# A change to a kernel

A Trainium2 kernel in raw Bass. Each change is traced through the code before it is run; then its result is given, and at the end why.

## The inputs

From the reference program:

~~~python
kernel_name = 'mk_gnn_ffn_d1_gnn_r8_70b83b'
~~~

The reference program's inputs, by name, type and shape:

~~~text
x: float32 [6250, 256]
src: int32 [106250]
dst: int32 [106250]
L0_gnn_W1: float32 [256, 512]
L0_gnn_b1: float32 [512]
L0_gnn_W2: float32 [512, 256]
L0_gnn_b2: float32 [256]
L0_ffn_router_w: float32 [8, 256]
L0_ffn_w1: float32 [8, 682, 256]
L0_ffn_w2: float32 [8, 256, 682]
L0_ffn_w3: float32 [8, 682, 256]
~~~

## The kernel

This version passes the check below. Parts that the changes do not touch are left out, as marked.

~~~python
import concourse.bass as bass
from concourse import mybir
from contextlib import ExitStack
RMAX = bass.bass_isa.ReduceOp.max
P = 128
N, C, H, E = 6250, 256, 682, 8
GH = 512
NT = (N + P - 1) // P
ROWS = NT * P
DUMP = ROWS
ALLR = ROWS + P
EDGES = 106250
GT = 8
EG = (EDGES + P * GT - 1) // (P * GT)
ET = EG * GT
QT = 4
NCOPY = 4
TG = 7
NG = NT // TG
FT = (2 * ROWS + E * (P - 1)) // P
MT = FT + 1
TAB = (E - 1) * ROWS + MT * P
HC = 341
KC = 6
KH = 114
W13 = 2 * 4 * HC
W2C = KC * C
W2B = E * W13
WCOLS = W2B + E * W2C
WCH = WCOLS // EG
SY, SX, SW, SH = 64.0, 64.0, 64.0, 4.0
EPS = 1e-5
assert NT == TG * NG and WCH * EG == WCOLS and EG % 2 == 0 and FT % 2 == 1 and NG == 7
def gnn_moe(nc, x, srcT, dstT, src_rows, gw1t, gb1t, gw2, gb2, rwt, wall, out):
    f32, f16, bf16 = mybir.dt.float32, mybir.dt.float16, mybir.dt.bfloat16
    i32, u32 = mybir.dt.int32, mybir.dt.uint32
    ALU, ACT, AX = mybir.AluOpType, mybir.ActivationFunctionType, mybir.AxisListType
    ds = bass.ds
    Offset = bass.IndirectOffsetOnAxis
    dram = lambda name, shape, dt: nc.dram_tensor(name, shape, dt).ap()
    agg = [dram(f"agg{r}", (ALLR, C), f32) for r in range(NCOPY)]
    yhl = dram("yhl", (ALLR, 2 * C), f16)
    xhat_d = dram("xhat_d", (ALLR, C), f32)
    srow_d = dram("srow_d", (2, ET * P), f16)
    table = dram("table", (TAB, 2), i32)
    tiled = lambda t: t.rearrange("(t p) c -> p t c", p=P)
    x_t, out_t, yhl_t, xhat_t = tiled(x), tiled(out), tiled(yhl), tiled(xhat_d)
    agg_t = [tiled(a) for a in agg]
    with ExitStack() as ctx:
        sb = lambda name, shape, dt: ctx.enter_context(nc.sbuf_tensor(name, shape, dt))
        sem = lambda name: ctx.enter_context(nc.semaphore(name))
        WH = sb("WH", [P, WCOLS], f16)
        WL = sb("WL", [P, WCOLS], f16)
# ... lines 54 to 66 left out
        iota_f = sb("iota_f", [P, P], f32)
        iota_h = sb("iota_h", [P, P], f16)
        pcol_i = sb("pcol_i", [P, 1], i32)
        pcol = sb("pcol", [P, 1], f32)
        ident = sb("ident", [P, P], f32)
        before = sb("before", [P, P], f16)
        ones_h = sb("ones_h", [P, P], f16)
        ones_r = sb("ones_r", [1, P], f32)
        mix = sb("mix", [2, P], f16)
        pow_i = sb("pow_i", [P, 1], i32)
        pow_b = sb("pow_b", [P, 1], bf16)
# ... lines 78 to 95 left out
        ROOM = 11520
        room = sb("room", [P, ROOM], f32)
        cur = [0]
        def take(words, dt, pattern=None, **sizes):
            v = room[:, cur[0]:cur[0] + words]
            cur[0] += words
            assert cur[0] <= ROOM, cur[0]
            if dt != f32:
                v = v.bitcast(dt)
            return v.rearrange(pattern, **sizes) if pattern else v
        ybuf = take(2 * GT * C, f16, "p (s k c) -> p s k c", s=2, k=GT)
        obuf = take(2 * GT * C, f32, "p (s k c) -> p s k c", s=2, k=GT)
        srow = take(GT * P, f16, "p (s n) -> p s n", s=2)
        wstage = take(2 * WCH, f32, "p (s n) -> p s n", s=2)
        eqb = take(QT * P, bf16, "p (q n) -> p q n", q=2)
        oneh = take(GT * P // 2, bf16, "p (k n) -> p k n", k=GT)
        msel = take(QT * P, f16, "p (q n) -> p q n", q=2)
        isdup = take(GT, f32)
        away = take(GT, f32)
        eidx = take(2 * GT, i32, "p (s k) -> p s k", s=2)
        gidx_b = take(1, i32)
        gw_a = room[:, 2 * GT * C:2 * GT * C + 8 * C].rearrange("p (j c) -> p j c", c=C)
        cur[0] = 0
        hsum = take(2 * TG * C, f32, "p (s t c) -> p s t c", s=2, t=TG)
        xres = take(2 * TG * C, f32, "p (s t c) -> p s t c", s=2, t=TG)
        xhat = take(TG * C, f32, "p (t c) -> p t c", t=TG)
        hT = take(2 * C, f32, "p (s k n) -> p s k n", s=2, k=2)
        xT = take(2 * C, f32, "p (s k n) -> p s k n", s=2, k=2)
        cur[0] = 0
        xg = take(2 * C, f32, "p (s c) -> p s c", s=2)
        xTh = take(C // 2, f16, "p (k n) -> p k n", k=2)
        xTl = take(C // 2, f16, "p (k n) -> p k n", k=2)
        sg = take(2 * HC, f32, "p (s n) -> p s n", s=2)
        hb = take(KC * KH, f32)
        hTh = take(KC * P // 2, f16, "p (j n) -> p j n", j=KC)
        hTl = take(KC * P // 2, f16, "p (j n) -> p j n", j=KC)
        yg = take(C, f32)
        slots = take(2 * MT, i32, "p (i w) -> p i w", w=2)
        slotsf = slots.bitcast(f32)
        bst = sb("bst", [P, TG, 6], f32)
        mv = sb("mv", [P, TG, 2], f32)
        rstd = sb("rstd", [P, TG], f32)
        mx = sb("mx", [P, TG, 8], f32)
        mxi = sb("mxi", [P, TG, 8], u32)
        sel = sb("sel", [P, 2, TG], f32)
        dif = sb("dif", [P, TG, 8], f32)
        exs = sb("exs", [P, TG, 8], f32)
        prb = sb("prb", [P, 4, TG], f32)
        oneh_e = sb("oneh_e", [P, 2, TG, E], f32)
        picked = sb("picked", [P, TG, E], f16)
        rank = sb("rank", [P, TG, E], f32)
        prod = sb("prod", [P, 2, TG, E], f32)
# ... lines 148 to 157 left out
        jump = sb("jump", [P, E], f32)
        tnum_i = sb("tnum_i", [P, MT], i32)
        tnum = sb("tnum", [P, MT], f32)
        past = sb("past", [P, MT], f32)
        acc_e = sb("acc_e", [P, MT], f32)
        acc_r = sb("acc_r", [P, MT], f32)
        meta = sb("meta", [P, 3, MT], i32)
        gidx = sb("gidx", [P, 2], i32)
        sidx = sb("sidx", [P, 1], i32)
        ps = ctx.enter_context(nc.psum_tensor("ps", [P, 8, 512], f32))
# ... lines 168 to 222 left out
        s_meta = sem("s_meta")
        s_slot = [sem(f"s_slot{s}") for s in range(2)]
        s_cp = sem("s_cp")
        s_xg = [sem(f"s_xg{s}") for s in range(2)]
        p_x = sem("p_x")
        a_x = sem("a_x")
        d_x = sem("d_x")
        p_h = sem("p_h")
        a_s = sem("a_s")
        d_h = sem("d_h")
# ... lines 233 to 239 left out
        ZW = 2560
        INIT_ALL = 16 * ((NCOPY - 1) * (ALLR // P * C // ZW) + 3 + 1 + 1 + 1 + 2 * NG)
        def part(v, i, n=1):
            return v[:, i:i + n] if isinstance(i, int) else v[:, ds(i, n)]
        def apart(eng):
            eng.nop(nofuse=True)
        def later(value):
            return not isinstance(value, int) or value > 0
        def turns(eng, body, count):
            body(0)
            with eng.Fori(1, count) as turn:
                body(turn)
        class Chain:
            def __init__(self, eng, s):
                self.eng, self.s, self.n, self.turn, self.start, self.steps = eng, s, 0, 0, 0, 0
            def __call__(self, ins):
                ins.then_inc(self.s, 1)
                self.n += 1
                self.eng.wait_ge(self.s, self.turn * self.steps + self.n)
                if self.steps:
                    apart(self.eng)
            def enter(self, turn, steps):
                if not self.steps:
                    self.start = self.n
                self.turn, self.steps, self.n = turn, steps, self.start
            def leave(self, count):
                assert self.n - self.start == self.steps, self.n - self.start
                self.n, self.turn, self.steps = self.start + count * self.steps, 0, 0
        @block.sync
        def _(sp):
# ... lines 270 to 285 left out
            for t in (agg[0], xhat_d, out):
                sp.dma_start(t[DUMP:ALLR, :], zeros[:, 0:C]).then_inc(s_init, 16)
            sp.dma_start(yhl[DUMP:ALLR, :], zeros[:, 0:C].bitcast(f16)).then_inc(s_init, 16)
            sp.wait_ge(s_tab, 1)
            sp.dma_start(table.rearrange("(p t) w -> p t w", p=P), tab_init).then_inc(s_init, 16)
# ... lines 291 to 300 left out
            def group_loads(g, s):
                win = sp.value_load(part(win_i[0:1, :], g), min_val=0, max_val=N - 1)
                sp.dma_start(srow[0:2, s, :], part(srow_d, g * GT * P, GT * P)).then_inc(s_row[s], 16)
                with sp.If(wide == 0):
                    for k in range(GT):
                        sp.dma_start(ybuf[16 * k:16 * k + 16, s, 0, :],
                                     yhl[ds(win + 16 * k, 16), :]).then_inc(s_win[s], 16)
                sp.dma_start(wstage[:, s, :], wall[g] if isinstance(g, int)
                             else wall[ds(g, 1), :, :].rearrange("a p n -> p (a n)")).then_inc(s_wst[s], 16)
            for g in range(2):
                group_loads(g, g)
# ... lines 312 to 322 left out
            def sum_loads(g, s):
                a, b = (agg_t[0][:, g * TG:(g + 1) * TG], x_t[:, g * TG:(g + 1) * TG]) if isinstance(g, int) \
                    else (agg_t[0][:, ds(g * TG, TG)], x_t[:, ds(g * TG, TG)])
                sp.dma_start(hsum[:, s, :, :], a).then_inc(s_h0[s], 16)
                sp.dma_start(xres[:, s, :, :], b).then_inc(s_xr[s], 16)
            def sum_loads_behind(g, s, turn):
                sp.wait_ge(s_ht, g * TG + TG)
                apart(sp)
                sp.wait_ge(s_xn, g * TG + TG)
                apart(sp)
                sp.wait_ge(s_st[s], turn * 16 + 16)
                apart(sp)
                sum_loads(g + 2, s)
            sum_loads(0, 0)
            sum_loads(1, 1)
            with sp.Fori(0, 2) as it:
                for s in range(2):
                    sum_loads_behind(it * 2 + s, s, it)
            sum_loads_behind(4, 0, 2)
            sp.wait_ge(s_meta, 1)
            sp.wait_ge(s_scat, 16 * 2 * NT)
            for s in range(2):
                sp.wait_ge(s_st[s], 16 * ((NG + 1 - s) // 2))
            sp.wait_ge(s_sth, 16 * NG)
            def slot_loads(it):
                for s in range(2):
                    i = it * 2 + s
                    row = sp.value_load(meta[0:1, 0, ds(i, 1)], min_val=0, max_val=TAB - P)
                    if later(it * 16):
                        sp.wait_ge(s_slot[s], it * 16)
                    apart(sp)
                    sp.dma_start(slots[:, ds(i, 1), :],
                                 table[ds(row, P), :].rearrange("(a p) w -> p a w", p=P)).then_inc(s_slot[s], 16)
            turns(sp, slot_loads, MT // 2)
        @block.gpsimd
        def _(pool):
            chain = Chain(pool, s_pool)
            chain(pool.memset(zeros, 0.0))
            chain(pool.iota(tab_init, pattern=[[1, TAB // P], [0, 2]], base=0, channel_multiplier=TAB // P))
            chain(pool.memset(tab_init[:, :, 1:2], 0))
            pool.sem_inc(s_zero, 1)
            chain(pool.iota(iota_i[:, :], pattern=[[1, P]], base=0, channel_multiplier=0))
            chain(pool.iota(pcol_i[:, :], pattern=[[0, 1]], base=0, channel_multiplier=1))
            chain(pool.iota(tnum_i[:, :], pattern=[[1, MT]], base=0, channel_multiplier=0))
            chain(pool.iota(pow_i[:, :], pattern=[[0, 1]], base=127 + 63, channel_multiplier=-1))
            chain(pool.memset(ident[:, :], 0.0))
            chain(pool.affine_select(out=ident[:, :], in_=ident[:, :], compare_op=ALU.not_equal, fill=1.0,
                                     base=0, pattern=[[-1, P]], channel_multiplier=1))
            chain(pool.memset(ones_h[:, :], 1.0))
            chain(pool.affine_select(out=before[:, :], in_=ones_h[:, :], compare_op=ALU.is_gt, fill=0.0,
                                     base=0, pattern=[[1, P]], channel_multiplier=-1))
            chain(pool.memset(ones_r[:, :], 1.0))
            chain(pool.memset(mix[:, :], 1.0))
            chain(pool.memset(mix[0:1, :], 64.0))
            pool.sem_inc(s_const, 1)
# ... lines 378 to 383 left out
            def edge_groups(it):
                for s in range(2):
                    g = it * 2 + s
                    with pool.If(wide == 1):
                        if later(g * 4):
                            pool.wait_ge(s_ob, g * 4)
                        for k in range(GT):
                            if later((it * GT + k) * 16):
                                pool.wait_ge(s_win[s], (it * GT + k) * 16)
                            pool.tensor_copy(gidx_b, dst_i[:, ds(g * GT + k, 1)]).then_inc(s_wcp, 1)
                            pool.wait_ge(s_wcp, g * GT + k + 1)
                            apart(pool)
# ... lines 396 to 399 left out
                    for k in range(GT):
# ... lines 401 to 406 left out
                        pool.indirect_dma_start(agg[r][:, :], Offset(ap=eidx[:, s, k:k + 1], axis=0),
                                                obuf[:, s, k, :], None, bounds_check=ALLR - 1, oob_is_err=True,
                                                compute_op=ALU.add).then_inc(s_add[r], 16)
                        if k == NCOPY - 1:
# ... lines 411 to 414 left out
            def add_copy(g, s, turn, r):
                if r == 1:
                    pool.wait_ge(s_h0[s], turn * 16 + 16)
                else:
                    pool.wait_ge(s_h3[s], turn * (16 * (NCOPY - 1)) + 16 * (r - 1))
                apart(pool)
                a = agg_t[r][:, g * TG:(g + 1) * TG] if isinstance(g, int) else agg_t[r][:, ds(g * TG, TG)]
                pool.dma_start(hsum[:, s, :, :], a, accum_op=ALU.add).then_inc(s_h3[s], 16)
            def scatter_group(g, adds):
                pool.wait_ge(s_pos, g + 1)
                apart(pool)
                for t in range(TG):
                    for k in range(2):
                        pool.indirect_dma_start(table[:, :], Offset(ap=place_i[:, k, t:t + 1], axis=0),
                                                load_[:, t, k, :], None).then_inc(s_scat, 16)
                    if adds and t in (1, 3, 5):
                        add_copy(*adds, 1 + (t - 1) // 2)
# ... lines 432 to 439 left out
            scatter_group(6, None)
            def fetch(i, s, seen, done, copies):
                pool.wait_ge(s_slot[s], seen)
                if later(done):
                    pool.wait_ge(p_x, done)
                pool.tensor_copy(gidx[:, s:s + 1], slots[:, i, 0:1] if isinstance(i, int)
                                 else slots[:, ds(i, 1), 0]).then_inc(s_cp, 1)
                pool.wait_ge(s_cp, copies)
                apart(pool)
                pool.indirect_dma_start(xg[:, s, :], None, xhat_d[:, :],
                                        Offset(ap=gidx[:, s:s + 1], axis=0)).then_inc(s_xg[s], 16)
            def add_out(i, copies):
                if later(i * 16):
                    pool.wait_ge(s_acc, i * 16)
                pool.tensor_copy(sidx[:, :], slots[:, i, 0:1] if isinstance(i, int)
                                 else slots[:, ds(i, 1), 0]).then_inc(s_cp, 1)
                pool.wait_ge(s_cp, copies)
                pool.wait_ge(d_y, i + 1)
                apart(pool)
                pool.indirect_dma_start(out[:, :], Offset(ap=sidx[:, :], axis=0), yg, None,
                                        bounds_check=ALLR - 1, oob_is_err=True,
                                        compute_op=ALU.add).then_inc(s_acc, 16)
            pool.wait_ge(s_sth, 16 * NG)
            for s in range(2):
                pool.wait_ge(s_st[s], 16 * ((NG + 1 - s) // 2))
            fetch(0, 0, 16, 0, 1)
            fetch(1, 1, 16, 0, 2)
            def tiles(it):
                for o in range(2):
                    i = it * 2 + 1 + o
                    fetch(i + 1, o, (it + 2) * 16 if o else (it + 2) * 16, i, it * 4 + 2 * o + 3)
                    add_out(i - 1, it * 4 + 2 * o + 4)
            turns(pool, tiles, FT // 2)
            add_out(FT - 1, 2 * FT + 1)
            pool.wait_ge(s_acc, 16 * FT)
        @block.tensor
        def _(pe):
            mm = nc.tensor.matmul
            pe.wait_ge(s_gw, 80)
            pe.wait_ge(s_const, 1)
            for k in range(2):
                for j in range(4):
                    mm(ps[:, k, 0:C], gw_a[:, j, k * P:(k + 1) * P], gw_a[:, 4 + j, :], start=j == 0, stop=j == 3)
            for j in range(4):
                mm(ps[0:1, 2, 0:C], b1col[:, j:j + 1], gw_a[:, 4 + j, :], start=j == 0, stop=False)
            mm(ps[0:1, 2, 0:C], ones_r[0:1, 0:1], b2row[:, :], start=False, stop=True).then_inc(s_w12, 1)
            pe.wait_ge(s_w12c, 1)
            pe.wait_ge(s_edges, 1)
            wide = pe.value_load(wide_i[0:1, 0:1], min_val=0, max_val=1)
            def edge_groups(it):
                for s in range(2):
                    g = it * 2 + s
                    pe.wait_ge(s_row[s], it * 16 + 16)
                    if later(g * 2):
                        pe.wait_ge(s_eq, g * 2)
                    for q in range(2):
                        mm(ps[:, q, :], mix[:, :], srow[0:2, s, q * QT * P:(q + 1) * QT * P],
                           start=True, stop=True).then_inc(s_bc, 1)
                    pe.wait_ge(s_one, g + 1)
                    if later(g):
                        pe.wait_ge(s_idx, g)
                    for q in range(2):
                        pe.wait_ge(s_eq, g * 2 + q + 1)
                        for k in range(QT):
                            e = eqb[:, q, k * P:(k + 1) * P]
                            mm(ps[:, 6, q * QT + k:q * QT + k + 1], e, pow_b[:, :], start=True, stop=True)
                        for k in range(QT):
                            e = eqb[:, q, k * P:(k + 1) * P]
                            last = mm(ps[:, 2 + q, k * P:(k + 1) * P], oneh[:, q * QT + k, :], e,
                                      start=True, stop=True)
                        last.then_inc(s_sel, 1)
                    pe.wait_ge(s_win[s], it * (16 * GT) + 16 * GT)
                    for j in range(GT // 2):
# ... lines 513 to 516 left out
                        for k in (2 * j, 2 * j + 1):
                            rows = ybuf[:, s, 0, :] if k == 0 else ybuf[:, s, ds(wide * k, 1), :]
                            m = msel[:, k // QT, (k % QT) * P:(k % QT + 1) * P]
                            for h in range(2):
                                y = rows[:, h * C:(h + 1) * C] if k == 0 else \
                                    rows[:, :, h * C:(h + 1) * C].rearrange("p a c -> p (a c)")
                                last = mm(ps[:, 4 + j % 2, (k % 2) * C:(k % 2 + 1) * C], m, y,
                                          start=h == 0, stop=h == 1)
                        last.then_inc(s_o, 1)
            turns(pe, edge_groups, EG // 2)
            def node_group(g, s, turn):
                pe.wait_ge(s_h3[s], turn * (16 * (NCOPY - 1)) + 16 * (NCOPY - 1))
                if later(g * TG):
                    pe.wait_ge(s_htc, g * TG)
                if later(g * TG):
                    pe.wait_ge(s_x2, g * TG)
                def turn_sum(t):
                    if t >= 2:
                        pe.wait_ge(s_htc, g * TG + t - 1)
                    for k in range(2):
                        last = nc.tensor.transpose(ps[:, t % 2, k * P:(k + 1) * P],
                                                   hsum[:, s, t, k * P:(k + 1) * P], ident[:, :])
                    last.then_inc(s_ht, 1)
                turn_sum(0)
                for t in range(TG):
                    if t + 1 < TG:
                        turn_sum(t + 1)
                    if t >= 2:
                        pe.wait_ge(s_x2, g * TG + t - 1)
                    pe.wait_ge(s_htc, g * TG + t + 1)
                    z = ps[:, 2 + t % 2, 0:C]
                    for k in range(2):
                        mm(z, hT[:, t % 2, k, :], w12[:, k, :], start=k == 0, stop=False)
                    mm(z, ones_r[:, :], b12[:, :], start=False, stop=True).then_inc(s_z, 1)
                def turn_x(t):
                    if t >= 2:
                        pe.wait_ge(s_xtc, g * TG + t - 1)
                    pe.wait_ge(s_xn, g * TG + t + 1)
                    for k in range(2):
                        last = nc.tensor.transpose(ps[:, 4 + t % 2, k * P:(k + 1) * P],
                                                   xhat[:, t, k * P:(k + 1) * P], ident[:, :])
                    last.then_inc(s_xt, 1)
                if later(g * TG):
                    pe.wait_ge(s_xtc, g * TG)
                if later(g):
                    pe.wait_ge(s_mx, g)
                turn_x(0)
                for t in range(TG):
                    if t + 1 < TG:
                        turn_x(t + 1)
                    pe.wait_ge(s_xtc, g * TG + t + 1)
                    for k in range(2):
                        last = mm(ps[:, 6, t * E:(t + 1) * E], xT[:, t % 2, k, :], rw_sb[:, k, :],
                                  start=k == 0, stop=k == 1)
                    last.then_inc(s_lg, 1)
                pe.wait_ge(s_pk, g + 1)
                if later(g):
                    pe.wait_ge(s_pos, g)
                flat = picked[:, :, :].rearrange("p t e -> p (t e)")
                mm(ps[:, 7, 0:TG * E], before[:, :], flat, start=True, stop=False, skip_group_check=True)
                for d in range(1, TG):
                    mm(ps[:, 7, d * E:TG * E], ones_h[:, :], flat[:, 0:(TG - d) * E], start=False,
                       stop=d == TG - 1, skip_group_check=True)
                for t in range(TG):
                    last = mm(ps[:, 7, 64:64 + E], ones_h[:, :], picked[:, t, :], start=t == 0, stop=t == TG - 1)
                last.then_inc(s_rk, 1)
            def node_groups(it):
                for s in range(2):
                    node_group(it * 2 + s, s, it)
            turns(pe, node_groups, 3)
            node_group(6, 0, 3)
            def turn_tile(i, s, seen):
                pe.wait_ge(s_xg[s], seen)
                if later(i):
                    pe.wait_ge(d_x, i)
                for k in range(2):
                    last = nc.tensor.transpose(ps[:, 6, k * P:(k + 1) * P], xg[:, s, k * P:(k + 1) * P], ident[:, :])
                last.then_inc(p_x, 1)
            def hidden(i, halves, col, first):
                for c in halves:
                    if not first:
                        pe.wait_ge(d_h, i * 2 - 1 + c)
                    for k, (xp, wp) in enumerate(((xTh, WH), (xTh, WL), (xTl, WH))):
                        for kk in range(2):
                            for m in range(2):
                                o = kk * 4 * HC + c * 2 * HC + m * HC
                                last = mm(ps[:, 2 * c + m, 0:HC], xp[:, kk, :], wp[:, ds(col + o, HC)],
                                          start=k == 0 and kk == 0, stop=k == 2 and kk == 1)
                    last.then_inc(p_h, 1)
            def turn_h(i):
                pe.wait_ge(d_h, i * 2 + 2)
                if later(i * 2):
                    pe.wait_ge(d_t, i * 2)
                for j in range(KC):
                    last = nc.tensor.transpose(ps[0:KH, 4 + j // 3, (j % 3) * P:(j % 3 + 1) * P],
                                               hb[:, j * KH:(j + 1) * KH], ident[:, :])
                    if j % 3 == 2:
                        last.then_inc(p_t, 1)
            def output(i, col):
                pe.wait_ge(d_t, i * 2 + 2)
                if later(i):
                    pe.wait_ge(d_y, i)
                for j in range(KC):
                    for n, (hp, wp) in enumerate(((hTh, WH), (hTh, WL), (hTl, WH))):
                        last = mm(ps[:, 7, 0:C], hp[0:KH, j, :], wp[0:KH, ds(col + j * C, C)],
                                  start=j == 0 and n == 0, stop=j == KC - 1 and n == 2)
                last.then_inc(p_y, 1)
            def column(row, i):
                v = meta[0:1, row, i:i + 1] if isinstance(i, int) else meta[0:1, row, ds(i, 1)]
                return pe.value_load(v, min_val=0 if row == 1 else W2B,
                                     max_val=(E - 1) * W13 if row == 1 else W2B + (E - 1) * W2C)
            pe.wait_ge(s_meta, 1)
            turn_tile(0, 0, 16)
            pe.wait_ge(d_x, 1)
            hidden(0, (0, 1), column(1, 0), True)
            turn_tile(1, 1, 16)
            def tiles(it):
                for o in range(2):
                    i = it * 2 + 1 + o
                    pe.wait_ge(d_x, i + 1)
                    w13 = column(1, i)
                    hidden(i, (0,), w13, False)
                    turn_h(i - 1)
                    hidden(i, (1,), w13, False)
                    output(i - 1, column(2, i - 1))
                    turn_tile(i + 1, o, it * 16 + 32)
            turns(pe, tiles, FT // 2)
            turn_h(FT - 1)
            output(FT - 1, column(2, FT - 1))
        @block.scalar
        def _(act):
            copy = lambda o, i, scale=1.0: nc.scalar.activation(o, i, ACT.Copy, scale=scale)
            act.wait_ge(s_w12, 1)
            copy(w12[:, :, :], ps[:, 0:2, 0:C])
            copy(b12[:, :], ps[0:1, 2, 0:C]).then_inc(s_w12c, 1)
            def roots(n):
                act.wait_ge(s_var, n)
                nc.scalar.activation(rstd[:, :], mv[:, :, 1], ACT.Sqrt).then_inc(s_sd, 1)
            with act.Fori(0, NG) as g:
                roots(g + 1)
                act.wait_ge(s_yn, g + 1)
                copy(y_all[:, ds(g * TG, TG), 0:C], x_all[:, ds(g * TG, TG), :], SY).then_inc(s_yh, 1)
            act.wait_ge(s_init, INIT_ALL)
            def edge_groups(it):
                for s in range(2):
                    g = it * 2 + s
                    for q in range(2):
                        act.wait_ge(s_sel, g * 2 + q + 1)
                        copy(msel[:, q, :], ps[:, 2 + q, :]).then_inc(s_selc, 1)
                    if later(g):
                        act.wait_ge(s_free, g)
                    for j in range(GT // 2):
                        act.wait_ge(s_o, g * 4 + j + 1)
                        copy(obuf[:, s, 2 * j:2 * j + 2, :], ps[:, 4 + j % 2, :].rearrange("p (k c) -> p k c", k=2),
                             1.0 / SY).then_inc(s_ob, 1)
                    act.wait_ge(s_wst[s], it * 16 + 16)
                    copy(WH[:, ds(g * WCH, WCH)], wstage[:, s, :], SW).then_inc(s_wh, 1)
            turns(act, edge_groups, EG // 2)
            def node_group(g, s):
                for t in range(TG):
                    act.wait_ge(s_ht, g * TG + t + 1)
                    if later(g * TG + (t - 1 if t >= 2 else 0)):
                        act.wait_ge(s_z, g * TG + (t - 1 if t >= 2 else 0))
                    copy(hT[:, t % 2, :, :], ps[:, t % 2, 0:C].rearrange("p (k n) -> p k n", k=2)).then_inc(s_htc, 1)
                act.wait_ge(s_x2, g * TG + TG)
                o = out_t[:, g * TG:(g + 1) * TG] if isinstance(g, int) else out_t[:, ds(g * TG, TG)]
                act.dma_start(o, xres[:, s, :, :]).then_inc(s_st[s], 16)
                roots(g + NG + 1)
                for t in range(TG):
                    act.wait_ge(s_xt, g * TG + t + 1)
                    if later(g * TG + (t - 1 if t >= 2 else 0)):
                        act.wait_ge(s_lg, g * TG + (t - 1 if t >= 2 else 0))
                    copy(xT[:, t % 2, :, :], ps[:, 4 + t % 2, 0:C].rearrange("p (k n) -> p k n", k=2)).then_inc(s_xtc, 1)
                o = xhat_t[:, g * TG:(g + 1) * TG] if isinstance(g, int) else xhat_t[:, ds(g * TG, TG)]
                act.dma_start(o, xhat).then_inc(s_sth, 16)
                act.wait_ge(s_mx, g + 1)
                nc.scalar.activation(exs[:, :, :], dif[:, :, :], ACT.Exp).then_inc(s_ex, 1)
            def node_groups(it):
                for s in range(2):
                    node_group(it * 2 + s, s)
            turns(act, node_groups, 3)
            node_group(6, 0)
            def high_x(i):
                act.wait_ge(p_x, i + 1)
                copy(xTh, ps[:, 6, 0:C].rearrange("p (k n) -> p k n", k=2), SX).then_inc(a_x, 1)
            def high_h(i):
                for c in range(2):
                    act.wait_ge(p_t, i * 2 + c + 1)
                    if c == 0:
                        if later(i):
                            act.wait_ge(p_y, i)
                    copy(hTh[0:KH, 3 * c:3 * c + 3, :],
                         ps[0:KH, 4 + c, 0:3 * P].rearrange("p (j n) -> p j n", j=3)).then_inc(a_t, 1)
            def silu(i, c, first=False):
                act.wait_ge(p_h, i * 2 + c + 1)
                if not first:
                    act.wait_ge(d_h, i * 2 - 1 + c)
                nc.scalar.activation(sg[:, c, :], ps[:, 2 * c, 0:HC], ACT.Silu,
                                     scale=1.0 / (SX * SW)).then_inc(a_s, 1)
            high_x(0)
            silu(0, 0, True)
            silu(0, 1, True)
            high_x(1)
            def tiles(it):
                for o in range(2):
                    i = it * 2 + 1 + o
                    silu(i, 0)
                    high_h(i - 1)
                    silu(i, 1)
                    high_x(i + 1)
            turns(act, tiles, FT // 2)
            high_h(FT - 1)
        @block.vector
        def _(dve):
            v = nc.vector
            chain = Chain(dve, s_dve)
            cp = v.tensor_copy
            dve.wait_ge(s_zero, 1)
            t0 = tab_init[:, :, 0]
            chain(v.tensor_scalar(t0, t0, P - 1, None, ALU.bitwise_and))
            v.tensor_scalar(t0, t0, DUMP, None, ALU.add).then_inc(s_tab, 1)
            dve.wait_ge(s_in, 48)
            chain(v.tensor_scalar(srow_s, srow_i, 6, None, ALU.logical_shift_right))
            chain(cp(srow_h[:, 0, :], srow_s))
            chain(v.tensor_scalar(srow_s, srow_i, 63, None, ALU.bitwise_and))
            cp(srow_h[:, 1, :], srow_s).then_inc(s_srow, 1)
            chain(cp(loc_f[:, :], dst_i[:, :]))
            grouped = loc_f[:, :].rearrange("p (g k) -> p g k", k=GT)
            v.tensor_reduce(ext[:, 0, :], grouped, AX.X, ALU.max)
            chain(v.tensor_reduce(ext[:, 1, :], grouped, AX.X, ALU.min))
# ... lines 747 to 771 left out
            def norms(src, n):
                for t in range(TG):
                    last = v.bn_stats(bst[:, t, :], src(t))
                chain(last)
                for t in range(TG):
                    last = v.bn_aggr(mv[:, t, :], bst[:, t, :])
                chain(last)
                v.tensor_scalar(mv[:, :, 1], mv[:, :, 1], EPS, None, ALU.add).then_inc(s_var, 1)
                dve.wait_ge(s_sd, n)
                chain(v.reciprocal(rstd[:, :], rstd[:, :]))
            def normed(out_, in_, t):
                return v.tensor_scalar(out_, in_, mv[:, t, 0:1], rstd[:, t:t + 1], ALU.subtract, ALU.mult)
            dve.wait_ge(s_x, 16 * NG)
            with dve.Fori(0, NG) as g:
                chain.enter(g, 3)
                tile = lambda t: x_all[:, ds(g * TG + t, 1), :].rearrange("p a c -> p (a c)")
                norms(tile, g + 1)
                for t in range(TG):
                    last = normed(tile(t), tile(t), t)
                last.then_inc(s_yn, 1)
                dve.wait_ge(s_yh, g + 1)
                v.scalar_tensor_tensor(y_all[:, ds(g * TG, TG), C:2 * C], x_all[:, ds(g * TG, TG), :], SY,
                                       y_all[:, ds(g * TG, TG), 0:C], ALU.mult, ALU.subtract).then_inc(s_yl, 1)
                chain.leave(NG)
            dve.wait_ge(s_init, INIT_ALL)
            def edge_groups(it):
                chain.enter(it, 2 * 3)
                for s in range(2):
# ... lines 800 to 802 left out
                    v.tensor_tensor(oneh, iota_h[:, :].unsqueeze(1).broadcast_to([P, GT, P]),
                                    loc_f[:, ds(g * GT, GT)].unsqueeze(2).broadcast_to([P, GT, P]),
                                    ALU.is_equal).then_inc(s_one, 1)
                    for q in range(2):
                        dve.wait_ge(s_bc, g * 2 + q + 1)
                        v.tensor_tensor(eqb[:, q, :].rearrange("p (k n) -> p k n", k=QT),
                                        ps[:, q, :].rearrange("p (k n) -> p k n", k=QT),
                                        src_f[:, ds(g * GT + q * QT, QT)].unsqueeze(2).broadcast_to([P, QT, P]),
                                        ALU.is_equal).then_inc(s_eq, 1)
                    if later(g):
# ... lines 813 to 816 left out
                    v.tensor_scalar(isdup, ps[:, 6, 0:GT], thr[:, 0:1], None, ALU.is_gt)
                    chain(v.tensor_scalar(away, src_f[:, ds(g * GT, GT)], -1.0, dumpcol[:, 0:1], ALU.mult, ALU.add))
                    chain(v.tensor_tensor(away, away, isdup, ALU.mult))
                    chain(v.tensor_tensor(away, away, src_f[:, ds(g * GT, GT)], ALU.add))
                    cp(eidx[:, s, :], away).then_inc(s_idx, 1)
                    dve.wait_ge(s_wh, g + 1)
                    v.scalar_tensor_tensor(WL[:, ds(g * WCH, WCH)], wstage[:, s, :], SW, WH[:, ds(g * WCH, WCH)],
                                           ALU.mult, ALU.subtract).then_inc(s_wl, 1)
            turns(dve, edge_groups, EG // 2)
            chain.leave(EG // 2)
            def over(col):
                return col.unsqueeze(2).broadcast_to([P, TG, E])
            def node_group(g, s, turn):
                dve.wait_ge(s_xr[s], turn * 16 + 16)
                for t in range(TG):
                    dve.wait_ge(s_z, g * TG + t + 1)
                    v.tensor_tensor(xres[:, s, t, :], ps[:, 2 + t % 2, 0:C], xres[:, s, t, :],
                                    ALU.add).then_inc(s_x2, 1)
                dve.wait_ge(s_x2, g * TG + TG)
                norms(lambda t: xres[:, s, t, :], g + NG + 1)
                if later(g * 16):
                    dve.wait_ge(s_sth, g * 16)
                if later(g * TG):
                    dve.wait_ge(s_xt, g * TG)
                for t in range(TG):
                    normed(xhat[:, t, :], xres[:, s, t, :], t).then_inc(s_xn, 1)
                dve.wait_ge(s_lg, g * TG + TG)
                apart(dve)
                logits = lambda t: ps[:, 6, t * E:(t + 1) * E]
                for t in range(TG):
                    last = v.max(mx[:, t, :], logits(t))
                chain(last)
                for t in range(TG):
                    last = v.max_index(mxi[:, t, :], mx[:, t, :], logits(t))
                chain(last)
                v.tensor_tensor(dif[:, :, :], mx[:, :, :], over(mx[:, :, 0]), ALU.subtract).then_inc(s_mx, 1)
                chain(cp(sel[:, :, :], mxi[:, :, 0:2].rearrange("p t k -> p k t")))
                for k in range(2):
                    last = v.tensor_tensor(oneh_e[:, k, :, :], iota_f[:, 0:E].unsqueeze(1).broadcast_to([P, TG, E]),
                                           over(sel[:, k, :]), ALU.is_equal)
                chain(last)
                v.tensor_tensor(picked[:, :, :], oneh_e[:, 0, :, :], oneh_e[:, 1, :, :], ALU.add).then_inc(s_pk, 1)
                dve.wait_ge(s_ex, g + 1)
                chain(v.tensor_reduce(prb[:, 0, :], exs[:, :, :], AX.X, ALU.add))
                chain(v.reciprocal(prb[:, 1, :], prb[:, 0, :]))
                chain(v.tensor_tensor(prb[:, 2, :], exs[:, :, 1], prb[:, 1, :], ALU.mult))
                chain(v.tensor_tensor(prb[:, 1, :], exs[:, :, 0], prb[:, 1, :], ALU.mult))
                chain(v.tensor_tensor(prb[:, 3, :], prb[:, 1, :], prb[:, 2, :], ALU.add))
                chain(v.tensor_scalar(prb[:, 3, :], prb[:, 3, :], 1e-9, None, ALU.add))
                chain(v.reciprocal(prb[:, 0, :], prb[:, 3, :]))
                if later(g * (16 * 2 * TG)):
                    dve.wait_ge(s_scat, g * (16 * 2 * TG))
                for k in range(2):
                    v.tensor_tensor(loadf[:, :, k, 1], prb[:, 1 + k, :], prb[:, 0, :], ALU.mult)
                    last = cp(load_[:, :, k, 0], tok[:, :])
                chain(last)
                chain(v.tensor_scalar(tok[:, :], tok[:, :], float(TG * P), None, ALU.add))
                dve.wait_ge(s_rk, g + 1)
                chain(v.tensor_tensor(rank[:, :, :], ps[:, 7, 0:TG * E].rearrange("p (t e) -> p t e", e=E),
                                      base[:, :].unsqueeze(1).broadcast_to([P, TG, E]), ALU.add))
                v.tensor_tensor(base[:, :], ps[:, 7, 64:64 + E], base[:, :], ALU.add)
                for k in range(2):
                    last = v.tensor_tensor(prod[:, k, :, :], oneh_e[:, k, :, :], rank[:, :, :], ALU.mult)
                chain(last)
                for k in range(2):
                    last = v.tensor_reduce(place[:, k, :], prod[:, k, :, :], AX.X, ALU.add)
                chain(last)
                cp(place_i[:, :, :], place[:, :, :]).then_inc(s_pos, 1)
            CS = 19
            def node_groups(it):
                chain.enter(it, 2 * CS)
                for s in range(2):
                    node_group(it * 2 + s, s, it)
# ... lines 890 to 892 left out
            dve.wait_ge(s_pos, NG)
            chain(v.tensor_scalar(cnt[:, :], iota_f[:, 0:E], -float(ROWS), float(P - 1), ALU.mult, ALU.add))
            chain(v.tensor_tensor(cnt[:, :], cnt[:, :], base[:, :], ALU.add))
            chain(cp(cnt_i[:, :], cnt[:, :]))
            chain(v.tensor_scalar(cnt_i[:, :], cnt_i[:, :], 7, None, ALU.logical_shift_right))
            chain(cp(ntl[:, :], cnt_i[:, :]))
            chain(v.tensor_scalar(jump[:, :], ntl[:, :], -float(P), float(ROWS), ALU.mult, ALU.add))
            chain(cp(tend[:, 0:1], ntl[:, 0:1]))
            for e in range(1, E):
                chain(v.tensor_tensor(tend[:, e:e + 1], tend[:, e - 1:e], ntl[:, e:e + 1], ALU.add))
            chain(v.memset(acc_e[:, :], 0.0))
            chain(v.tensor_scalar(acc_r[:, :], tnum[:, :], float(P), None, ALU.mult))
            for e in range(E - 1):
                chain(v.tensor_scalar(past[:, :], tnum[:, :], tend[:, e:e + 1], None, ALU.is_ge))
                v.tensor_tensor(acc_e[:, :], acc_e[:, :], past[:, :], ALU.add)
                chain(v.scalar_tensor_tensor(acc_r[:, :], past[:, :], jump[:, e:e + 1], acc_r[:, :], ALU.mult, ALU.add))
            cp(meta[:, 0, :], acc_r[:, :])
            v.tensor_scalar(meta[:, 1, :], acc_e[:, :], float(W13), None, ALU.mult)
            chain(v.tensor_scalar(meta[:, 2, :], acc_e[:, :], float(W2C), float(W2B), ALU.mult, ALU.add))
            v.memset(hb[:, H:KC * KH], 0.0).then_inc(s_meta, 1)
            def low_x(i):
                dve.wait_ge(a_x, i + 1)
                v.scalar_tensor_tensor(xTl, ps[:, 6, 0:C].rearrange("p (k n) -> p k n", k=2), SX, xTh,
                                       ALU.mult, ALU.subtract).then_inc(d_x, 1)
            def low_h(i):
                for c in range(2):
                    dve.wait_ge(a_t, i * 2 + c + 1)
                    if c == 0:
                        if later(i):
                            dve.wait_ge(p_y, i)
                    v.tensor_tensor(hTl[0:KH, 3 * c:3 * c + 3, :],
                                    ps[0:KH, 4 + c, 0:3 * P].rearrange("p (j n) -> p j n", j=3),
                                    hTh[0:KH, 3 * c:3 * c + 3, :], ALU.subtract).then_inc(d_t, 1)
            def gated(i, c):
                dve.wait_ge(a_s, i * 2 + c + 1)
                if later(i * 2):
                    dve.wait_ge(p_t, i * 2)
                v.scalar_tensor_tensor(hb[:, c * HC:(c + 1) * HC], ps[:, 2 * c + 1, 0:HC], SH / (SX * SW),
                                       sg[:, c, :], ALU.mult, ALU.mult).then_inc(d_h, 1)
            def weighed(i, s, turn):
                dve.wait_ge(p_y, i + 1)
                if later(i * 16):
                    dve.wait_ge(s_acc, i * 16)
                dve.wait_ge(s_slot[s], turn * 16 + 16)
                gate = slotsf[:, i, 1:2] if isinstance(i, int) else slotsf[:, ds(i, 1), 1]
                v.tensor_scalar(yg, ps[:, 7, 0:C], gate, 1.0 / (SH * SW), ALU.mult, ALU.mult).then_inc(d_y, 1)
            low_x(0)
            gated(0, 0)
            gated(0, 1)
            low_x(1)
            def tiles(it):
                for o in range(2):
                    i = it * 2 + 1 + o
                    low_h(i - 1)
                    gated(i, 0)
                    gated(i, 1)
                    weighed(i - 1, o, it)
                    low_x(i + 1)
            turns(dve, tiles, FT // 2)
            low_h(FT - 1)
            weighed(FT - 1, (FT - 1) % 2, FT // 2)
def kernel(**inputs):
    import numpy as np
    import concourse.bacc as bacc
    from concourse.bass_utils import run_bass_kernel_spmd
    a = {k: np.asarray(v) for k, v in inputs.items()}
    pad = np.pad
    src = pad(a["src"], (0, ET * P - EDGES), constant_values=DUMP)
    dst = pad(a["dst"], (0, ET * P - EDGES), constant_values=N - 1)
    w1, w3 = (a[n].transpose(0, 2, 1).reshape(E, 2, P, 2, 1, HC) for n in ("L0_ffn_w1", "L0_ffn_w3"))
    w13 = np.concatenate([w1, w3], axis=4).reshape(E * 2, P, 4 * HC).transpose(1, 0, 2).reshape(P, -1)
    w2 = pad(a["L0_ffn_w2"].transpose(0, 2, 1), ((0, 0), (0, KC * KH - H), (0, 0))).reshape(E * KC, KH, C)
    w2 = pad(w2, ((0, 0), (0, P - KH), (0, 0))).transpose(1, 0, 2).reshape(P, -1)
    wall = np.concatenate([w13, w2], axis=1).reshape(P, EG, WCH).transpose(1, 0, 2)
    arrays = {
        "x": pad(a["x"], ((0, ALLR - N), (0, 0))),
        "srcT": src.reshape(ET, P).T, "dstT": dst.reshape(ET, P).T, "src_rows": src.reshape(P, ET),
        "gw1t": a["L0_gnn_W1"].T, "gb1t": a["L0_gnn_b1"].reshape(GH // P, P).T,
# ... lines 971 to 973 left out
    arrays = {f"{k}_dram": np.ascontiguousarray(v) for k, v in arrays.items()}
    nc = bacc.Bacc("TRN2", target_bir_lowering=False, num_devices=1)
    args = [nc.dram_tensor(k, v.shape, mybir.dt.from_np(v.dtype), kind="ExternalInput").ap()
            for k, v in arrays.items()]
    out = nc.dram_tensor("out_dram", (ALLR, C), mybir.dt.float32, kind="ExternalOutput").ap()
# ... lines 979 to 982 left out
~~~

## The check

Each version is built for the chip and then run in the instruction-level simulator with its race detector on. The run must end, and the outputs must be finite and agree with the reference within bounds. A version can fail by a data race, a semaphore race, a deadlock, NaN or inf, wrong values, a read of memory that it has not written, or a refusal by the build. The simulator fills memory that was never written with NaN and refuses most reads of bytes that still belong to an earlier tile. The race detector takes semaphore waits and drains, with what follows from them, as order. Queue order serves between TensorE's matmuls and transposes, except in the row-tile case below; on another engine it does not order a compute instruction's write after an earlier compute instruction's read, whatever the distance. It also counts as data races, when nothing orders them, two engines on one PSUM bank and 32-partition quadrant, reads included; two matmuls from different row tiles of one tiling mode into one bank and quadrant; and two Pool instructions in which different Q7 cores both read or both write the same 16 partitions, the cores being counted from each operand's start partition. A wait on an engine's compute instruction covers its earlier compute instructions. Most reads of SBUF or PSUM bytes last written under another tensor's name are refused, padding included.

## Change 1, to the kernel above

~~~diff
--- before.py
+++ after.py
@@ -18,7 +18,7 @@
 TG = 7
 NG = NT // TG
 FT = (2 * ROWS + E * (P - 1)) // P
-MT = FT + 1
+MT = FT + 3
 TAB = (E - 1) * ROWS + MT * P
 HC = 341
 KC = 6
@@ -123,8 +123,8 @@
         xT = take(2 * C, f32, "p (s k n) -> p s k n", s=2, k=2)
         cur[0] = 0
         xg = take(2 * C, f32, "p (s c) -> p s c", s=2)
-        xTh = take(C // 2, f16, "p (k n) -> p k n", k=2)
-        xTl = take(C // 2, f16, "p (k n) -> p k n", k=2)
+        xTh = take(C, f16, "p (s k n) -> p s k n", s=2, k=2)
+        xTl = take(C, f16, "p (s k n) -> p s k n", s=2, k=2)
         sg = take(2 * HC, f32, "p (s n) -> p s n", s=2)
         hb = take(KC * KH, f32)
         hTh = take(KC * P // 2, f16, "p (j n) -> p j n", j=KC)
@@ -462,16 +462,18 @@
             pool.wait_ge(s_sth, 16 * NG)
             for s in range(2):
                 pool.wait_ge(s_st[s], 16 * ((NG + 1 - s) // 2))
-            fetch(0, 0, 16, 0, 1)
-            fetch(1, 1, 16, 0, 2)
+            for i in range(3):
+                fetch(i, i % 2, i // 2 * 16 + 16, i - 1, i + 1)
             def tiles(it):
                 for o in range(2):
                     i = it * 2 + 1 + o
-                    fetch(i + 1, o, (it + 2) * 16 if o else (it + 2) * 16, i, it * 4 + 2 * o + 3)
-                    add_out(i - 1, it * 4 + 2 * o + 4)
+                    fetch(i + 2, 1 - o, it * 16 + 32 + 16 * o, i + 1, it * 4 + 2 * o + 4)
+                    add_out(i - 1, it * 4 + 2 * o + 5)
             turns(pool, tiles, FT // 2)
-            add_out(FT - 1, 2 * FT + 1)
+            add_out(FT - 1, 2 * FT + 2)
             pool.wait_ge(s_acc, 16 * FT)
+            pool.wait_ge(s_xg[0], 16 * (FT // 2 + 2))
+            pool.wait_ge(s_xg[1], 16 * (FT // 2 + 1))
         @block.tensor
         def _(pe):
             mm = nc.tensor.matmul
@@ -592,7 +594,7 @@
                 for k in range(2):
                     last = nc.tensor.transpose(ps[:, 6, k * P:(k + 1) * P], xg[:, s, k * P:(k + 1) * P], ident[:, :])
                 last.then_inc(p_x, 1)
-            def hidden(i, halves, col, first):
+            def hidden(i, s, halves, col, first):
                 for c in halves:
                     if not first:
                         pe.wait_ge(d_h, i * 2 - 1 + c)
@@ -600,7 +602,7 @@
                         for kk in range(2):
                             for m in range(2):
                                 o = kk * 4 * HC + c * 2 * HC + m * HC
-                                last = mm(ps[:, 2 * c + m, 0:HC], xp[:, kk, :], wp[:, ds(col + o, HC)],
+                                last = mm(ps[:, 2 * c + m, 0:HC], xp[:, s, kk, :], wp[:, ds(col + o, HC)],
                                           start=k == 0 and kk == 0, stop=k == 2 and kk == 1)
                     last.then_inc(p_h, 1)
             def turn_h(i):
@@ -628,18 +630,19 @@
             pe.wait_ge(s_meta, 1)
             turn_tile(0, 0, 16)
             pe.wait_ge(d_x, 1)
-            hidden(0, (0, 1), column(1, 0), True)
+            hidden(0, 0, (0,), column(1, 0), True)
             turn_tile(1, 1, 16)
+            hidden(0, 0, (1,), column(1, 0), True)
             def tiles(it):
                 for o in range(2):
                     i = it * 2 + 1 + o
+                    w13, w2 = column(1, i), column(2, i - 1)
+                    turn_h(i - 1)
                     pe.wait_ge(d_x, i + 1)
-                    w13 = column(1, i)
-                    hidden(i, (0,), w13, False)
-                    turn_h(i - 1)
-                    hidden(i, (1,), w13, False)
-                    output(i - 1, column(2, i - 1))
+                    hidden(i, 1 - o, (0,), w13, False)
                     turn_tile(i + 1, o, it * 16 + 32)
+                    hidden(i, 1 - o, (1,), w13, False)
+                    output(i - 1, w2)
             turns(pe, tiles, FT // 2)
             turn_h(FT - 1)
             output(FT - 1, column(2, FT - 1))
@@ -696,9 +699,11 @@
                     node_group(it * 2 + s, s)
             turns(act, node_groups, 3)
             node_group(6, 0)
-            def high_x(i):
+            def high_x(i, s):
                 act.wait_ge(p_x, i + 1)
-                copy(xTh, ps[:, 6, 0:C].rearrange("p (k n) -> p k n", k=2), SX).then_inc(a_x, 1)
+                if not isinstance(i, int) or i > 1:
+                    act.wait_ge(p_h, i * 2 - 2)
+                copy(xTh[:, s, :, :], ps[:, 6, 0:C].rearrange("p (k n) -> p k n", k=2), SX).then_inc(a_x, 1)
             def high_h(i):
                 for c in range(2):
                     act.wait_ge(p_t, i * 2 + c + 1)
@@ -713,17 +718,17 @@
                     act.wait_ge(d_h, i * 2 - 1 + c)
                 nc.scalar.activation(sg[:, c, :], ps[:, 2 * c, 0:HC], ACT.Silu,
                                      scale=1.0 / (SX * SW)).then_inc(a_s, 1)
-            high_x(0)
+            high_x(0, 0)
             silu(0, 0, True)
+            high_x(1, 1)
             silu(0, 1, True)
-            high_x(1)
             def tiles(it):
                 for o in range(2):
                     i = it * 2 + 1 + o
+                    high_h(i - 1)
                     silu(i, 0)
-                    high_h(i - 1)
+                    high_x(i + 1, o)
                     silu(i, 1)
-                    high_x(i + 1)
             turns(act, tiles, FT // 2)
             high_h(FT - 1)
         @block.vector
@@ -910,9 +915,10 @@
             v.tensor_scalar(meta[:, 1, :], acc_e[:, :], float(W13), None, ALU.mult)
             chain(v.tensor_scalar(meta[:, 2, :], acc_e[:, :], float(W2C), float(W2B), ALU.mult, ALU.add))
             v.memset(hb[:, H:KC * KH], 0.0).then_inc(s_meta, 1)
-            def low_x(i):
+            def low_x(i, s):
                 dve.wait_ge(a_x, i + 1)
-                v.scalar_tensor_tensor(xTl, ps[:, 6, 0:C].rearrange("p (k n) -> p k n", k=2), SX, xTh,
+                v.scalar_tensor_tensor(xTl[:, s, :, :], ps[:, 6, 0:C].rearrange("p (k n) -> p k n", k=2), SX,
+                                       xTh[:, s, :, :],
                                        ALU.mult, ALU.subtract).then_inc(d_x, 1)
             def low_h(i):
                 for c in range(2):
@@ -936,18 +942,18 @@
                 dve.wait_ge(s_slot[s], turn * 16 + 16)
                 gate = slotsf[:, i, 1:2] if isinstance(i, int) else slotsf[:, ds(i, 1), 1]
                 v.tensor_scalar(yg, ps[:, 7, 0:C], gate, 1.0 / (SH * SW), ALU.mult, ALU.mult).then_inc(d_y, 1)
-            low_x(0)
+            low_x(0, 0)
             gated(0, 0)
+            low_x(1, 1)
             gated(0, 1)
-            low_x(1)
             def tiles(it):
                 for o in range(2):
                     i = it * 2 + 1 + o
                     low_h(i - 1)
                     gated(i, 0)
+                    low_x(i + 1, o)
                     gated(i, 1)
                     weighed(i - 1, o, it)
-                    low_x(i + 1)
             turns(dve, tiles, FT // 2)
             low_h(FT - 1)
             weighed(FT - 1, (FT - 1) % 2, FT // 2)
~~~

### Trace

1. The hunks, in order.
- `MT = FT + 3`: sizes slots, meta, tnum, past, acc_e and acc_r; also TAB, table, tab_init and the trips of `slot_loads`.
- `xTh`, `xTl`: C words each, two slots by `s`; later views in `room` move up.
- Pool: three fetches ahead, `fetch(i + 2, 1 - o, ...)`, new copy counts, tail waits on s_xg.
- PE: `hidden` takes `s`; prelude is T0, H0c0, T1, H0c1; body is turn_h, H c0, turn_tile, H c1, output (banks 0 to 7).
- ACT: `high_x(i, s)` adds a wait on p_h; order high_h, silu 0, high_x, silu 1.
- DVE: `low_x(i, s)`, moved between the two `gated` calls.

2. Sizes. ROWS = 6272, FT = 13560 // 128 = 105, MT = 108. TAB = 43904 + 13824 = 57728 = 451 * 128, so the `(p t) w` view divides. `slot_loads` runs 54 turns over columns 0 to 107. The largest row is 7 * 6272 + 107 * 128 = TAB - 128, exactly `max_val=TAB - P`. Tiles past the last expert hold only `tab_init` rows, DUMP plus 0 to 127, and xhat_d has those rows zeroed. The declaration of tab_init is left out; its printed DMA and operations follow TAB.

3. Room layout. xg 0-512, xTh 512-768, xTl 768-1024, sg to 1706, hb to 2390, hTh to 2774, hTl to 3158, yg to 3414, slots to 3630, below 11520. Each of xTh and xTl is 256 words, 512 f16, equal to 2 * 2 * 128. SBUF growth outside room is some tens of bytes per partition.

4. hsum ends at word 3584, so slots now reaches 46 words into `xres[:, 0]`. Can a slot load overwrite xres too early? SP waits `s_meta`, which DVE raises after its last reads of xres, and `s_st[s]` at 64 and 48, which cover the stores out of xres. No reader is left, and all views are one tensor, `room`. The same waits cover the hsum bytes under slots; the hb pad at words 2388-2390 is written by DVE after transposes it has followed through s_ht, s_htc and s_z.

5. Pool counts. Prelude: fetch(0, 0, 16, -1, 1), fetch(1, 1, 16, 0, 2), fetch(2, 0, 32, 1, 3). Negative and zero `done` are skipped by `later`. Fetch 2 waits p_x >= 1, and T0 needs only fetch 0.
- it = 0, o = 0, i = 1: fetch(3, 1, 32, 2, 4), add_out(0, 5). Tile 3 is the second load on s_slot[1], so 32 is right.
- o = 1, i = 2: fetch(4, 0, 48, 3, 6), add_out(1, 7). Tile 4 is the third on s_slot[0], 48.
- it = 25, i = 51: fetch(53, 1, 432, 52, 104); 53 // 2 + 1 = 27, times 16 is 432.
- it = 51, i = 104: fetch(106, 0, 864, 105, 210), add_out(103, 211). SP makes 54 loads on s_slot[0], 864. Then add_out(104, 212) matches `2 * FT + 2`.

6. Is xg or gidx overwritten while in use? Fetch j waits p_x >= j - 1, so the transpose of tile j - 2 has ended, and PE had waited for that tile's s_xg. Both the xg slot and the gidx column are free. At the end s_xg[0] has 54 fetches (0 to 106) and s_xg[1] has 53; the tail asks for 16 * 54 and 16 * 53. These are reached, so the tail does not hang.

7. PE slots. Tile i uses xTh slot 1 - o: i = 1 slot 1, i = 2 slot 0; `high_x(i + 1, o)` writes tile 2 to slot 0 and tile 3 to slot 1. The parities agree. `turn_tile(i + 1, o, it * 16 + 32)`: tile 2 wants 32 on s_xg[0], tile 3 wants 32 on s_xg[1], tile 105 (it = 51) wants 848 = 53 * 16. Each is right.

8. Can ACT overwrite xTh while PE still reads it? `act.wait_ge(p_h, i * 2 - 2)` for tile 2 is p_h >= 2, both halves of tile 0; for tile 105 it is 208, both halves of tile 103. DVE writes xTl only after a_x >= i + 1, so it inherits that wait. DVE's read of xTh for tile i - 2 ended before that hidden, by `pe.wait_ge(d_x, i + 1)` in its own trip. `hidden(0, ...)` is covered by `pe.wait_ge(d_x, 1)`.

9. PSUM. Bank 6: turn_tile(i + 1) waits d_x >= i + 1, after ACT's and DVE's reads of tile i, and DVE reads behind a_x. The prelude's T1 has d_x >= 1. Banks 2c and 2c + 1: hidden(i, c) waits d_h >= 2i - 1 + c, which is gated(i - 1, c) and hence silu(i - 1, c). Banks 4 and 5: turn_h(i - 1) waits d_t >= 2i - 2, after high_h and low_h of tile i - 2. Bank 7: output waits d_y. The Trainium skill's PSUM page names one bank and quadrant shared by two engines as the collision; each pair here has a wait between.

10. SBUF reuse around the reordering. hb: gated(i, c) waits p_t >= 2i, all transposes of tile i - 1. hTh and hTl: p_y >= i covers output(i - 1), which had waited d_t >= 2i, so DVE's reads of hTh are covered too. sg: silu waits d_h >= 2i - 1 + c. yg: weighed waits s_acc.

11. Is there a cycle? In trip i PE's turn_h(i - 1) wants d_h >= 2i, made by gated(i - 1, 1) in the previous DVE trip; low_x(i) stands before it there, so d_x >= i + 1 follows. ACT's high_h(i - 1) wants p_t of that transpose. silu(i, 0) wants H c0. high_x(i + 1) wants p_x >= i + 2, from turn_tile between the halves, and p_h >= 2i, already reached. silu(i, 1) wants H c1, which waits only d_h >= 2i. DVE's low_h, gated 0, low_x, gated 1 follow that order, and output wants d_t >= 2i from low_h(i - 1). Pool's fetch for tile i + 1 was issued one trip before. The prelude T0, H0c0, T1, H0c1 meets silu 0, high_x 1, silu 1 equally. Last trip i = 104: T105, then turn_h(104), high_h(104), low_h(104) and weighed(104, 0, 52) with s_slot[0] >= 848. No cycle forms.

12. Slot column 107 is the one load nobody waits for: SP's last wait on s_slot[1] is 848, Pool's is 848 for tile 105. Does it race? No instruction touches column 107 otherwise, and an extra increment of a rising count cannot spoil a wait already due at 848; loads on one semaphore are kept one at a time by `sp.wait_ge(s_slot[s], it * 16)`, which respects the Trainium skill's DMA page on two DMAs sharing a count. It is issued long before the 105 tiles finish. How the end of the kernel treats an unwaited DMA is not printed, a residual doubt.

13. Weighing. No printed line gives a fault. The riskiest new access is ACT's early write of the double-buffered xTh between silu halves; `act.wait_ge(p_h, i * 2 - 2)` closes it. The forecast is a pass, with the doubt on the unwaited last slot load.

Verdict before the run: it passes the check (chance of passing: 80 in 100).

### Result

The version failed with a semaphore race.

~~~text
SemaphoreRace: The program ends on core 0 but no engine of the core is ordered after these semaphore increments. Wait for each on core 0 before the program ends (a plain Pool drain also waits for Pool's own DMAs):
  semaphore $167 s_slot1: SP (I-631) (incremented it to 864)
~~~

## Trying a fix

Step 12 found it: `s_slot1` at 864 is the column 107 load, issued by SP because `MT = FT + 3` gives 54 turns. Waits on it stop at 848. A wait for `MT // 2 * 16` is missing; SP, the issuer, can supply it after its loop. `s_slot0` already has Pool's 864.

~~~diff
--- before.py
+++ after.py
@@ -355,4 +355,5 @@
                                  table[ds(row, P), :].rearrange("(a p) w -> p a w", p=P)).then_inc(s_slot[s], 16)
             turns(sp, slot_loads, MT // 2)
+            sp.wait_ge(s_slot[1], MT // 2 * 16)
         @block.gpsimd
         def _(pool):
~~~

SP makes 54 loads on `s_slot[1]`, so the count reaches exactly 864 and the new wait is met without any other engine. It stands after the last load, so it holds back nothing. The other tail counts, 864 and 848 on s_xg and 212 on s_cp, are waited for, and d_x at 106 is followed by the last `weighed`. A race or wrong value hidden behind this message remains the only risk. Chance of passing: 91 in 100.

The patched version passed the check.

The run confirms that one added wait at 864 satisfies the check with the rest of the change in place; the patched version was not run on a chip. The patch cures the fault: SP is ordered after the completed column 107 load. It adds no order beyond that load, keeps both prefetch and double buffering, and gives up nothing of the change. No other printed place shows the same slip.

## Why change 1 failed

The deciding rule comes from the message: some engine must be ordered after every DMA's semaphore increment before the program ends. Before the change MT was 106, so the last loads were columns 104 and 105. Both counts ended at 848, and Pool's fetches of those two tiles waited for them.

On a chip no instruction reads column 107, so the outputs would likely be unharmed. The Trainium skill's DMA page says that only the full count shows that data has landed. Harm from a transfer outstanding at the end is unclear and not run.

The trace in hindsight. Step 12 reached the exact place, with SP's and Pool's last waits correctly at 848. It then asked only whether the load collides with another access or spoils a later wait. It leaned on "It is issued long before the 105 tiles finish", which is a guess about time and gives no order.

Calling the end of the kernel a "residual doubt" set aside what the printed code suggests. Pool ends with `pool.wait_ge(s_acc, 16 * FT)`, and the change itself adds tail waits on s_xg that cover the surplus fetch of tile 106. The surplus slot load had no counterpart until the patched version.

Step 13, "No printed line gives a fault", is therefore false. The counts in steps 2, 3, 5 and 7 recount correctly, and neither run contradicts steps 8 to 11.

To carry over. When a change adds trips or prefetches to a DMA loop, compare the final value of each semaphore that its DMAs raise with the highest value any engine waits for. Under this check a surplus load whose data nobody reads still needs a wait before the program ends; by the message, a plain Pool drain also serves for Pool's own DMAs.
